# A change to a kernel

A Trainium2 kernel in raw Bass. Each change is traced through the code before it is run; then its result is given, and at the end why.

## The inputs

From the reference program:

~~~python
kernel_name = 'mk_lm_tower_d1_tok_ids256_r4_1782e4'
~~~

The reference program's inputs, by name, type and shape:

~~~text
x: int32 [64, 200]
L0_tok_item_emb: float32 [50001, 64]
L0_tok_pos_emb: float32 [200, 64]
L0_tok_ln0_w: float32 [64]
L0_tok_ln0_b: float32 [64]
L0_tok_cw: float32 [2, 101, 64, 2]
L0_tok_fln_w: float32 [2, 64]
L0_tok_fln_b: float32 [2, 64]
L0_tok_d1_w: float32 [2, 64, 256]
L0_tok_d1_b: float32 [2, 256]
L0_tok_d2_w: float32 [2, 256, 64]
L0_tok_d2_b: float32 [2, 64]
L0_tok_iln_w: float32 [2, 64]
L0_tok_iln_b: float32 [2, 64]
L0_attn_Wq: float32 [64, 512]
L0_attn_Wk: float32 [64, 512]
L0_attn_Wv: float32 [64, 512]
L0_attn_Wo: float32 [512, 64]
L0_ffn_Wr: float32 [64, 8]
L0_ffn_br: float32 [8]
L0_ffn_ln_g: float32 [8, 64]
L0_ffn_ln_b: float32 [8, 64]
L0_ffn_W1: float32 [8, 64, 256]
L0_ffn_b1: float32 [8, 256]
L0_ffn_W2: float32 [8, 256, 64]
L0_ffn_b2: float32 [8, 64]
~~~

## The kernel

This version passes the check below. Parts that the changes do not touch are left out, as marked.

~~~python
from contextlib import ExitStack
import concourse.bass as bass
from concourse import mybir
F32 = mybir.dt.float32
F16 = mybir.dt.float16
I32 = mybir.dt.int32
ALU = mybir.AluOpType
ACT = mybir.ActivationFunctionType
AX_X = mybir.AxisListType.X
RMAX = bass.bass_isa.ReduceOp.max
BATCH = 64
SEQ = 200
HID = 64
DFF = 256
HEADS = 8
EXPERTS = 8
EDIM = 256
LAYERS = 2
P = 128
S = SEQ // 2
TILES = 2 * BATCH
GT = 8
GROUPS = TILES // GT
# ... lines 24 to 29 stand in the diff
CSTEPS = HID // CH
EPS_TOK = 1e-12
EPS_LN = 1e-5
ds = bass.ds
# ... lines 34 to 38 left out
def first(g):
    return isinstance(g, int) and g == 0
# ... lines 41 to 61 left out
def build(nc, x, emb, pos, ln0_w, ln0_b, cw, fln_w, fln_b, d1_w, d1_b, d2_w, d2_b, iln_w, iln_b,
          wq, wk, wv, wo, wr, br, ln_g, ln_b, w1, b1, w2, b2, dft_re, dft_im, eye, selector, iota8,
          kern_dram, out):
    ctx = ExitStack()
    names = {}
    def sem(name):
        if name not in names:
            names[name] = ctx.enter_context(nc.semaphore(name))
        return names[name]
    def sb(stack, name, shape, dt=F32):
# ... lines 72 to 77 stand in the diff
        NHALF, PHALF = sb(ctx, "NHALF", [P, GT]), sb(ctx, "PHALF", [P, GT])
        EPS_T, EPS_L = sb(ctx, "EPS_T", [P, GT]), sb(ctx, "EPS_L", [P, GT])
        D1Z = sb(ctx, "D1Z", [P, LAYERS, 2, DFF])
# ... lines 81 to 92 stand in the diff
        W2S = sb(ctx, "W2S", [P, EXPERTS, 2, HID])
        B1S = sb(ctx, "B1S", [P, EXPERTS, 2])
        B2S = sb(ctx, "B2S", [P, EXPERTS])
        BR = sb(ctx, "BR", [S, EXPERTS])
        SEL = sb(ctx, "SEL", [P, EXPERTS, HID], F16)
        IOTA = sb(ctx, "IOTA", [S, EXPERTS])
        MX = sb(ctx, "MX", [P, 4])
        SC = sb(ctx, "SC", [P, 4])
        with ExitStack() as st:
# ... lines 102 to 107 left out
            GB = sb(st, "GB", [S, LAYERS, HID])
            CW0 = sb(st, "CW0", [S, LAYERS, HID, 2])
            KERN = sb(st, "KERN", [HID, LAYERS, LAGS])
            WX = sb(st, "WX", [HID, 3, HEADS * HID])
            WXT = sb(st, "WXT", [HID, 3, HEADS, 2, HID])
            WO = sb(st, "WO", [HID, HEADS, HID])
            AN = sb(st, "AN", [P, HEADS, HID])
            BN = sb(st, "BN", [P, HEADS, HID])
# ... lines 116 to 118 left out
            LB = sb(st, "LB", [HID, EXPERTS])
            WRN = sb(st, "WRN", [P, EXPERTS])
            MXP = sb(st, "MXP", [P, 4])
            INV = sb(st, "INV", [P, 4])
# ... lines 123 to 131 left out
            SS, RS, RT = (sb(st, f"n_{n}", [S, GT]) for n in ("SS", "RS", "RT"))
# ... lines 133 to 211 left out
            def _(pe):
# ... lines 213 to 228 left out
                for e in range(EXPERTS):
                    for c in range(2):
                        last = nc.tensor.matmul(B1P[:, e, c:c + 1], W1R[:, e, c * P:(c + 1) * P], LB[:, e:e + 1],
                                                start=True, stop=True)
                last.then_inc(sem("b1_done"), 1)
            @block.vector
# ... lines 235 to 258 stand in the diff
                nc.vector.tensor_copy(BN[:], BP_[:]).then_inc(sem("ab_copied"), 1)
                dve.wait_ge(sem("ab_copied"), 2)
                dve.wait_ge(sem("w1_scaled"), 1)
                flat = [AN[:].rearrange("p h d -> p (h d)"), BN[:].rearrange("p h d -> p (h d)"),
                        W1N[:].rearrange("p h d -> p (h d)"), WRN[:]]
# ... lines 264 to 287 stand in the diff
                    xv = xg.rearrange("s (b u) h -> s b u h", u=2)
                    nc.vector.tensor_tensor(xv, xv, POS[:].unsqueeze(1).broadcast_to([S, GT // 2, 2, HID]),
                                            ALU.add).then_inc(sem("pos_added"), 1)
# ... lines 291 to 295 left out
                def scale(g, b):
                    dve.wait_ge(sem("n_sq"), g + 1)
                    count = [NEWTON * g]
                    def link(ins):
                        ins.then_inc(sem("n_newton"), 1)
                        count[0] += 1
                        dve.wait_ge(sem("n_newton"), count[0])
# ... lines 303 to 305 left out
                    link(v.tensor_scalar(RS[:].bitcast(I32), SS[:].bitcast(I32), -0.5, float(0x5F3759DF), ALU.mult, ALU.add))
                    for _ in range(4):
                        link(v.tensor_tensor(RT[:], RS[:], RS[:], ALU.mult))
# ... lines 309 to 323 stand in the diff
                    YP = [pb(st, f"YP{l}_{i}", [S, CH, TILES]) for i in range(NT)]
                    block = st.enter_context(nc.Block())
# ... lines 326 to 361 left out
                with ExitStack() as st:
                    def two(name, shape, dt=F32):
                        return [sb(st, f"{name}{l}_{i}", shape, dt) for i in range(2)]
# ... lines 365 to 371 left out
                    PT = pb(st, f"f_PT{l}", [P, 512])
                    PH = [pb(st, f"f_PH{l}_{i}", [P, 512]) for i in range(4)]
                    PY = [pb(st, f"f_PY{l}_{i}", [P, 512]) for i in range(2)]
                    PR = pb(st, f"f_PR{l}", [S, GT, HID])
# ... lines 376 to 381 stand in the diff
                            nc.vector.reduce_sum(SUM[b][:, k, :], src, AX_X).then_inc(sem(f"f_sum{k}"), 1)
# ... lines 383 to 386 left out
                        def squares(k, g, b):
                            dve.wait_ge(sem(f"f_sq{k}"), gb + g + 1)
                            nc.vector.reduce_sum(SS[b][:, k, :], SQ[b][:, k], AX_X).then_inc(sem(f"f_ss{k}"), 1)
                        def scale(k, g, b, out_):
                            dve.wait_ge(sem(f"f_rs{k}"), gb + g + 1)
                            nc.vector.tensor_tensor(out_, CEN[b][:, k], RS[b][:, k, :].unsqueeze(2).broadcast_to([S, GT, HID]),
                                                    ALU.mult).then_inc(sem(f"f_norm{k}"), 1)
# ... lines 394 to 407 left out
                        def scale_out(g, b):
# ... lines 409 to 412 left out
                            scale(1, g, b, HB[b][:])
                            dve.wait_ge(sem("f_norm1"), gb + g + 1)
                            nc.vector.tensor_tensor(HB[b][:], HB[b][:], LASTW[:].unsqueeze(1).broadcast_to([S, GT, HID]),
# ... lines 416 to 423 stand in the diff
                    @block.scalar
                    def _(act):
                        def square(k, g, b):
                            act.wait_ge(sem(f"f_cen{k}"), gb + g + 1)
                            nc.scalar.activation(SQ[b][:, k], CEN[b][:, k], ACT.Square, scale=HID ** -0.5).then_inc(sem(f"f_sq{k}"), 1)
# ... lines 429 to 434 left out
                        def gelu(g, b):
                            if late(g):
                                act.wait_ge(sem("f_y"), gb + g - 1)
                            for i in range(4):
                                par, c = divmod(i, 2)
# ... lines 440 to 446 stand in the diff
                        def rstd(k, g, b):
                            pool.wait_ge(sem(f"f_ss{k}"), gb + g + 1)
                            nc.gpsimd.tensor_tensor(RS[b][:, k, :], SS[b][:, k, :], EPS_T[0:S, :], ALU.add).then_inc(sem(f"f_var{k}"), 1)
# ... lines 450 to 456 stand in the diff
                            pe.wait_ge(sem("f_norm0"), gb + g + 1)
                            if not first(g):
# ... lines 459 to 480 left out
                        def transpose_out(g, b):
                            pe.wait_ge(sem("f_r"), gb + g + 1)
                            if not first(g):
                                pe.wait_ge(sem("f_cen1"), gb + g)
                            for p in range(GT // 2):
# ... lines 486 to 492 stand in the diff
            SUM, SS, RS = two("a_SUM", [S, PT_]), two("a_SS", [S, PT_]), two("a_RS", [S, PT_])
# ... lines 494 to 504 stand in the diff
            block = st.enter_context(nc.Block())
            def exists(p):
# ... lines 507 to 512 stand in the diff
                    nc.vector.reduce_sum(SUM[b][:], tiles_of(p), AX_X).then_inc(sem("a_sum"), 1)
                    dve.wait_ge(sem("a_sum"), p + 1)
                    nc.vector.scalar_tensor_tensor(CEN[b][:], SUM[b][:].unsqueeze(2).broadcast_to([S, PT_, HID]),
                                                   -1.0 / HID, tiles_of(p), ALU.mult, ALU.add).then_inc(sem("a_cen"), 1)
                def squares(p, b):
                    dve.wait_ge(sem("a_sq"), p + 1)
                    nc.vector.reduce_sum(SS[b][:], SQ[b][:], AX_X).then_inc(sem("a_ss"), 1)
                def scale(p, b):
# ... lines 521 to 523 left out
                    nc.vector.tensor_tensor(XN[b][:], CEN[b][:].unsqueeze(2).broadcast_to([S, PT_, 2, HID]),
# ... lines 525 to 574 stand in the diff
                def rstd(p, b):
                    pool.wait_ge(sem("a_ss"), p + 1)
# ... lines 577 to 583 stand in the diff
                    act.wait_ge(sem("a_cen"), p + 1)
# ... lines 585 to 631 stand in the diff
                    last.then_inc(sem("a_xt"), 1)
                def values(p, b, i):
                    pe.wait_ge(sem("a_l2"), p + 1)
                    if not (isinstance(p, int) and p == 0 and i == 0):
                        pe.wait_ge(sem("a_u_sb"), p * PT_ + i)
# ... lines 637 to 661 stand in the diff
                                                    AT[h % 2][:, bb, jc * SEQ:(jc + 1) * SEQ],
                                                    start=(h == 0 and jc == 0), stop=(h == HEADS - 1 and jc == 1))
                    last.then_inc(sem("a_av"), 1)
                def transpose_out(p, b):
                    pe.wait_ge(sem("a_relu"), p + 1)
# ... lines 667 to 705 stand in the diff
            SUM, SS, RS, RV, VR = (two(f"m_{n}", [S, GT]) for n in ("SUM", "SS", "RS", "RV", "VR"))
            CEN, SQ, XN = two("m_CEN", [S, GT, HID]), two("m_SQ", [S, GT, HID]), two("m_XN", [S, GT, 2, HID])
            H2, L2 = two("m_H2", [P, 2, NC], F16), two("m_L2", [P, 2, NC], F16)
            LOG, EQ, OH1, OH2 = (sb(st, f"m_{n}", [S, GT, EXPERTS]) for n in ("LOG", "EQ", "OH1", "OH2"))
# ... lines 710 to 715 left out
            WT = two("m_WT", [P, 2, NC], F16)
# ... lines 717 to 719 left out
            ACC = two("m_ACC", [P, NC])
# ... lines 721 to 725 left out
            PY = pb(st, "m_PY", [P, 512])
            PW = pb(st, "m_PW", [P, 512])
# ... lines 728 to 730 left out
            def exists(g):
                return not isinstance(g, int) or 0 <= g < GROUPS
            @block.sync
            def _(sp):
                for g in range(GROUPS):
                    sp.wait_ge(sem("m_out"), g + 1)
# ... lines 737 to 743 stand in the diff
                nc.vector.memset(ZERO[:], 0.0).then_inc(sem("m_init"), 1)
                nc.vector.memset(ETILE[:], 2.718281828459045).then_inc(sem("m_init"), 1)
                nc.vector.tensor_copy(EYE16[:], EYE[0:S, 0:S]).then_inc(sem("m_init"), 1)
# ... lines 747 to 749 left out
                def centre(g, b):
                    nc.vector.reduce_sum(SUM[b][:], tiles_of(g), AX_X).then_inc(sem("m_sum"), 1)
                    dve.wait_ge(sem("m_sum"), g + 1)
                    nc.vector.scalar_tensor_tensor(CEN[b][:], SUM[b][:].unsqueeze(2).broadcast_to([S, GT, HID]),
                                                   -1.0 / HID, tiles_of(g), ALU.mult, ALU.add).then_inc(sem("m_cen"), 1)
                def squares(g, b):
                    dve.wait_ge(sem("m_sq"), g + 1)
                    nc.vector.reduce_sum(SS[b][:], SQ[b][:], AX_X).then_inc(sem("m_ss"), 1)
                def scale(g, b):
                    dve.wait_ge(sem("m_rs"), g + 1)
                    nc.vector.tensor_tensor(XN[b][:], CEN[b][:].unsqueeze(2).broadcast_to([S, GT, 2, HID]),
                                            RS[b][:].unsqueeze(2).unsqueeze(3).broadcast_to([S, GT, 2, HID]),
                                            ALU.mult).then_inc(sem("m_norm"), 1)
# ... lines 763 to 767 left out
                def route(g, b, part):
                    step = [NR * g + (0, 7, 13)[part]]
                    def link(ins):
                        ins.then_inc(sem("m_route"), 1)
                        step[0] = step[0] + 1
                        dve.wait_ge(sem("m_route"), step[0])
                    def bc(t):
                        return t[:].unsqueeze(2).broadcast_to([S, GT, EXPERTS])
# ... lines 776 to 788 left out
                    elif part == 1:
# ... lines 790 to 795 left out
                        v.tensor_tensor(DF[:], M2[:], M1[:], ALU.subtract).then_inc(sem("m_diff"), 1)
                    else:
                        dve.wait_ge(sem("m_exp"), g + 1)
# ... lines 799 to 813 stand in the diff
                    dve.wait_ge(sem("m_w"), n + 1)
                    nc.vector.tensor_copy(WBS[e % 2][:], PW[:, 0:NC]).then_inc(sem("m_wbs"), 1)
# ... lines 816 to 870 left out
                    def link(ins):
                        ins.then_inc(sem("m_stat"), 1)
                        step[0] = step[0] + 1
                        pool.wait_ge(sem("m_stat"), step[0])
# ... lines 875 to 882 left out
                    def link(ins):
                        ins.then_inc(sem("m_stat2"), 1)
                        step[0] = step[0] + 1
                        pool.wait_ge(sem("m_stat2"), step[0])
# ... lines 887 to 926 left out
                def square(g, b):
                    act.wait_ge(sem("m_cen"), g + 1)
                    nc.scalar.activation(SQ[b][:], CEN[b][:], ACT.Square, scale=HID ** -0.5).then_inc(sem("m_sq"), 1)
                def high(g, b):
                    act.wait_ge(sem("m_xt"), g + 1)
                    for i in range(2):
                        nc.scalar.copy(H2[b][:, i, :], PT[i][:, 0:NC]).then_inc(sem("m_h2"), 1)
# ... lines 934 to 1062 left out
    consts = {
        "dft_re": (fold * _np.cos(angle)).astype(_np.float32),
        "dft_im": (-fold * _np.sin(angle)).astype(_np.float32),
        "eye": _np.eye(P, dtype=_np.float32),
        "selector": sel,
        "iota8": (_np.arange(EXPERTS) - EXPERTS).astype(_np.float32),
# ... lines 1069 to 1079 left out
~~~

## The check

Each version is built for the chip and then run in the instruction-level simulator with its race detector on. The run must end, and the outputs must be finite and agree with the reference within bounds. A version can fail by a data race, a semaphore race, a deadlock, NaN or inf, wrong values, a read of memory that it has not written, or a refusal by the build. The simulator fills memory that was never written with NaN and refuses most reads of bytes that still belong to an earlier tile. The race detector takes semaphore waits and drains, with what follows from them, as order. Queue order serves between TensorE's matmuls and transposes, except in the row-tile case below; on another engine it does not order a compute instruction's write after an earlier compute instruction's read, whatever the distance. It also counts as data races, when nothing orders them, two engines on one PSUM bank and 32-partition quadrant, reads included; two matmuls from different row tiles of one tiling mode into one bank and quadrant; and two Pool instructions in which different Q7 cores both read or both write the same 16 partitions, the cores being counted from each operand's start partition. A wait on an engine's compute instruction covers its earlier compute instructions. Most reads of SBUF or PSUM bytes last written under another tensor's name are refused, padding included.

## Change 1, to the kernel above

~~~diff
--- before.py
+++ after.py
@@ -24,6 +24,7 @@
 NC = GT // 2 * S
 PT_ = 4
 PAIRS = BATCH // 2
+AHEAD = 2
 NBIN = SEQ // 2 + 1
 LAGS = SEQ + S
 CH = 4
@@ -72,6 +73,7 @@
         return stack.enter_context(nc.sbuf_tensor(name, shape, dt))
     def pb(stack, name, shape, dt=F32):
         return stack.enter_context(nc.psum_tensor(name, shape, dt))
+    zs = ExitStack()
     with ctx:
         X = sb(ctx, "X", [P, TILES, HID])
         EYE = sb(ctx, "EYE", [P, P])
@@ -81,12 +83,13 @@
         D2 = sb(ctx, "D2", [P, LAYERS, 2, HID])
         D1B = sb(ctx, "D1B", [P, LAYERS, 2])
         D2B = sb(ctx, "D2B", [P, LAYERS])
+        BSUM = sb(ctx, "BSUM", [P, HID])
         FW = sb(ctx, "FW", [P, LAYERS])
         FB = sb(ctx, "FB", [P, LAYERS])
         LASTW = sb(ctx, "LASTW", [S, HID])
         LASTB = sb(ctx, "LASTB", [S, HID])
         CBIAS = sb(ctx, "CBIAS", [S, LAYERS, HID])
-        AS = sb(ctx, "AS", [P, HEADS, P], F16)
+        AS = sb(ctx, "AS", [P, HEADS, HID], F16)
         BS = sb(ctx, "BS", [P, HEADS, HID], F16)
         W1S = sb(ctx, "W1S", [P, EXPERTS, EDIM], F16)
         WRS = sb(ctx, "WRS", [P, EXPERTS], F16)
@@ -235,24 +238,25 @@
             def _(dve):
                 nc.vector.memset(D1Z[:], 0.0).then_inc(sem("cleared"), 1)
                 for tile, value in ((NHALF, -0.5), (PHALF, 0.5), (EPS_T, EPS_TOK), (EPS_L, EPS_LN)):
-                    nc.vector.memset(tile[:], value).then_inc(sem("consts"), 1)
+                    nc.vector.memset(tile[:], value)
                 dve.wait_ge(sem("small_loads"), n_small)
+                count = [0]
+                def link(ins):
+                    ins.then_inc(sem("prepared"), 1)
+                    count[0] += 1
+                    dve.wait_ge(sem("prepared"), count[0])
                 for l in range(LAYERS):
                     dve.wait_ge(sem("kernel_summed"), l + 1)
-                    nc.vector.tensor_copy(KERN[:, l, :], KP[:, l, 0:LAGS]).then_inc(sem("k_a"), 1)
-                    dve.wait_ge(sem("k_a"), l + 1)
-                    nc.vector.tensor_scalar(KERN[:, l, S - 1:S], KERN[:, l, S - 1:S], 1.0, None,
-                                            ALU.add).then_inc(sem("k_b"), 1)
-                    dve.wait_ge(sem("k_b"), l + 1)
+                    link(nc.vector.tensor_copy(KERN[:, l, :], KP[:, l, 0:LAGS]))
+                    link(nc.vector.tensor_scalar(KERN[:, l, S - 1:S], KERN[:, l, S - 1:S], 1.0, None, ALU.add))
                     nc.vector.tensor_scalar(KERN[:, l, :], KERN[:, l, :], GAIN[:, l:l + 1], None,
                                             ALU.mult).then_inc(sem("kernel_ready"), 1)
-                    nc.vector.tensor_scalar(CBIAS[:, l, :], CW0[:, l, :, 0], 1.0, None, ALU.add).then_inc(sem("cb_a"), 1)
-                    dve.wait_ge(sem("cb_a"), l + 1)
-                    nc.vector.tensor_tensor(CBIAS[:, l, :], CBIAS[:, l, :], GB[:, l, :], ALU.mult).then_inc(sem("cb_b"), 1)
+                    link(nc.vector.tensor_scalar(CBIAS[:, l, :], CW0[:, l, :, 0], 1.0, None, ALU.add))
+                    nc.vector.tensor_tensor(CBIAS[:, l, :], CBIAS[:, l, :], GB[:, l, :], ALU.mult)
                 nc.vector.tensor_tensor(W1N[:], W1N[:], LG[:].unsqueeze(2).broadcast_to([P, EXPERTS, EDIM]),
                                         ALU.mult).then_inc(sem("w1_scaled"), 1)
                 dve.wait_ge(sem("b1_done"), 1)
-                nc.vector.tensor_tensor(B1S[:], B1S[:], B1P[:], ALU.add).then_inc(sem("b1_ready"), 1)
+                nc.vector.tensor_tensor(B1S[:], B1S[:], B1P[:], ALU.add)
                 dve.wait_ge(sem("a_done"), 1)
                 nc.vector.tensor_copy(AN[:], AP_[:]).then_inc(sem("ab_copied"), 1)
                 dve.wait_ge(sem("b_done"), 1)
@@ -264,24 +268,19 @@
                 for i, w in enumerate(flat):
                     nc.vector.reduce_max(MXP[:, i:i + 1], w, AX_X, apply_absolute_value=True).then_inc(sem("maxima"), 1)
                 dve.wait_ge(sem("max_all"), 1)
-                nc.vector.tensor_scalar(MX[:], MX[:], 1e-30, None, ALU.max).then_inc(sem("mx_guard"), 1)
-                dve.wait_ge(sem("mx_guard"), 1)
-                nc.vector.reciprocal(INV[:], MX[:]).then_inc(sem("mx_inv"), 1)
-                nc.vector.tensor_copy(SC[:], MX[:]).then_inc(sem("sc_a"), 1)
-                dve.wait_ge(sem("sc_a"), 1)
-                nc.vector.tensor_scalar(SC[:, 0:1], SC[:, 0:1], float(HID) ** 0.5, None, ALU.mult).then_inc(sem("sc_b"), 1)
-                dve.wait_ge(sem("mx_inv"), 1)
-                dst = [AS[:, :, 0:HID], BS[:], W1S[:], WRS[:]]
+                link(nc.vector.tensor_scalar(MX[:], MX[:], 1e-30, None, ALU.max))
+                nc.vector.tensor_copy(SC[:, 2:4], MX[:, 2:4])
+                nc.vector.tensor_scalar(SC[:, 0:1], MX[:, 0:1], 0.5 * float(HID) ** 0.5, None, ALU.mult)
+                nc.vector.tensor_scalar(SC[:, 1:2], MX[:, 1:2], 0.5, None, ALU.mult)
+                link(nc.vector.reciprocal(INV[:], MX[:]))
+                dst = [AS[:], BS[:], W1S[:], WRS[:]]
                 src = [AN[:], BN[:], W1N[:], WRN[:]]
                 for i in range(4):
-                    nc.vector.tensor_scalar(src[i], src[i], INV[:, i:i + 1], None, ALU.mult).then_inc(sem("normed"), 1)
-                    dve.wait_ge(sem("normed"), i + 1)
-                    nc.vector.tensor_copy(dst[i], src[i]).then_inc(sem("high"), 1)
-                    dve.wait_ge(sem("high"), i + 1)
-                    nc.vector.tensor_tensor(dst[i][HID:], src[i][HID:], dst[i][HID:], ALU.subtract).then_inc(sem("low"), 1)
-                dve.wait_ge(sem("low"), 4)
-                nc.vector.tensor_copy(AS[:, :, HID:], AS[:, :, 0:HID]).then_inc(sem("a_twice"), 1)
-                dve.wait_ge(sem("a_twice"), 1)
+                    link(nc.vector.tensor_scalar(src[i], src[i], INV[:, i:i + 1], None, ALU.mult))
+                    link(nc.vector.tensor_copy(dst[i], src[i]))
+                    nc.vector.tensor_tensor(dst[i][HID:], src[i][HID:], dst[i][HID:], ALU.subtract)
+                link(nc.vector.reduce_sum(BSUM[:], BN[:].rearrange("p h d -> p d h"), AX_X))
+                nc.vector.tensor_scalar(BSUM[:], BSUM[:], 0.5, None, ALU.mult)
                 def centre(g, b):
                     dve.wait_ge(sem(f"gathered{g}"), 16 * GT)
                     xg = X[0:S, g * GT:(g + 1) * GT, :]
@@ -309,15 +308,15 @@
                         link(v.scalar_tensor_tensor(RT[:], RT[:], -0.5, SS[:], ALU.mult, ALU.mult))
                         link(v.scalar_tensor_tensor(RS[:], RT[:], 1.5, RS[:], ALU.add, ALU.mult))
                     v.tensor_tensor(X[0:S, g * GT:(g + 1) * GT, :], CEN[b][:],
-                                    RS[:].unsqueeze(2).broadcast_to([S, GT, HID]), ALU.mult).then_inc(sem("n_out"), 1)
+                                    RS[:].unsqueeze(2).broadcast_to([S, GT, HID]), ALU.mult)
                 for g in range(GROUPS + 1):
                     if g < GROUPS:
                         centre(g, g % 2)
                     if g > 0:
                         scale(g - 1, (g - 1) % 2)
+        Z = sb(zs, "Z", [P, TILES, HID])
         for l in range(LAYERS):
             with ExitStack() as lay:
-                Z = sb(lay, f"Z{l}", [P, TILES, HID])
                 with ExitStack() as st:
                     NT = 4
                     T = [sb(st, f"T{l}_{i}", [S, CH, SEQ]) for i in range(NT)]
@@ -376,6 +375,7 @@
                     block = st.enter_context(nc.Block())
                     gb = l * GROUPS
                     last_layer = l == LAYERS - 1
+                    count = AHEAD if last_layer else GROUPS
                     @block.vector
                     def _(dve):
                         def centre(k, src, g, b):
@@ -416,8 +416,8 @@
                                                     ALU.mult).then_inc(sem("f_lastw"), 1)
                             dve.wait_ge(sem("f_lastw"), g + 1)
                             nc.vector.tensor_tensor(xg, HB[b][:], LASTB[:].unsqueeze(1).broadcast_to([S, GT, HID]),
-                                                    ALU.add).then_inc(sem("f_lastb"), 1)
-                        pipelined(dve, GROUPS, 2, [
+                                                    ALU.add)
+                        pipelined(dve, count, 2, [
                             (lambda g, b: centre(0, Z[0:S, ds(g * GT, GT), :], g, b), 0), (scale_in, 1), (residual, 2),
                             (lambda g, b: squares(0, g, b), 0), (centre_out, 2), (scale_out, 3),
                             (lambda g, b: squares(1, g, b), 2)])
@@ -440,7 +440,7 @@
                                 act.wait_ge(sem("f_h"), 4 * (gb + g) + i + 1)
                                 nc.scalar.activation(G[b][:, par, c, :], PH[i][:, 0:NC], ACT.Gelu,
                                                      bias=D1B[:, l, c:c + 1]).then_inc(sem("f_gelu"), 1)
-                        pipelined(act, GROUPS, 2, [(lambda g, b: square(0, g, b), 0), (affine, 1),
+                        pipelined(act, count, 2, [(lambda g, b: square(0, g, b), 0), (affine, 1),
                                                    (gelu, 1), (lambda g, b: square(1, g, b), 2)])
                     @block.gpsimd
                     def _(pool):
@@ -450,7 +450,7 @@
                             pool.wait_ge(sem(f"f_var{k}"), gb + g + 1)
                             nc.gpsimd.tensor_tensor(RS[b][:, k, :], RS[b][:, k, :], NHALF[0:S, 0:GT],
                                                     ALU.pow).then_inc(sem(f"f_rs{k}"), 1)
-                        pipelined(pool, GROUPS, 2, [(lambda g, b: rstd(0, g, b), 0), (lambda g, b: rstd(1, g, b), 2)])
+                        pipelined(pool, count, 2, [(lambda g, b: rstd(0, g, b), 0), (lambda g, b: rstd(1, g, b), 2)])
                     @block.tensor
                     def _(pe):
                         def transpose_in(g, b):
@@ -486,7 +486,7 @@
                                 last = nc.tensor.transpose(PR[:, 2 * p:2 * p + 2, :], R[b][:, p * S:(p + 1) * S],
                                                            EYE[:])
                             last.then_inc(sem("f_rt"), 1)
-                        pipelined(pe, GROUPS, 2, [(transpose_in, 1), (transpose_out, 2), (up, 1), (down, 1)])
+                        pipelined(pe, count, 2, [(transpose_in, 1), (transpose_out, 2), (up, 1), (down, 1)])
         with ExitStack() as st:
             def two(name, shape, dt=F32):
                 return [sb(st, f"{name}_{i}", shape, dt) for i in range(2)]
@@ -494,11 +494,21 @@
             CEN, SQ, XN = two("a_CEN", [S, PT_, HID]), two("a_SQ", [S, PT_, HID]), two("a_XN", [S, PT_, 2, HID])
             H2, L2 = two("a_H2", [P, NC], F16), two("a_L2", [P, NC], F16)
             U = two("a_U", [S, PT_, HEADS, HID])
-            TS = two("a_TS", [P, NC], F16)
+            TS = two("a_TS", [P, 2, NC], F16)
             AT = two("a_AT", [S, 2, NC])
             RO = two("a_RO", [P, SEQ])
-            PT = pb(st, "a_PT", [P, 512])
+            XS = two("a_XS", [P, 2])
+            CB = two("a_CB", [P, 1])
             PU = pb(st, "a_PU", [P, 512])
+            PT = PU
+            fSUM, fSS, fRS = (sb(st, f"x_{n}", [S, 2, GT]) for n in ("SUM", "SS", "RS"))
+            fCEN, fSQ = (sb(st, f"x_{n}", [S, 2, GT, HID]) for n in ("CEN", "SQ"))
+            fXN, fHB = (sb(st, f"x_{n}", [S, GT, HID]) for n in ("XN", "HB"))
+            fXT, fR = (sb(st, f"x_{n}", [P, NC]) for n in ("XT", "R"))
+            fG = sb(st, "x_G", [P, 4, NC])
+            PF = pb(st, "x_PF", [P, 512])
+            PFR = PF[0:S, :].rearrange("s (t h) -> s t h", h=HID)
+            L1 = LAYERS - 1
             PTT = pb(st, "a_PTT", [P, 512])
             PO = pb(st, "a_PO", [P, 512])
             PS = [pb(st, f"a_PS{i}", [P, 2, 512]) for i in range(2)]
@@ -507,6 +517,15 @@
                 return not isinstance(p, int) or 0 <= p < PAIRS
             def tiles_of(p):
                 return X[0:S, ds(p * PT_, PT_), :]
+            def grouped(eng, begin, main):
+                begin()
+                main(0)
+                with eng.Fori(1, GROUPS - AHEAD) as g:
+                    main(g)
+                for g in range(GROUPS - AHEAD, GROUPS):
+                    main(g)
+            def fed(g):
+                return not isinstance(g, int) or g + AHEAD < GROUPS
             @block.vector
             def _(dve):
                 def centre(p, b):
@@ -525,50 +544,98 @@
                                             RS[b][:].unsqueeze(2).unsqueeze(3).broadcast_to([S, PT_, 2, HID]),
                                             ALU.mult).then_inc(sem("a_norm"), 1)
                 def low(p, b):
-                    dve.wait_ge(sem("a_h2"), p + 1)
+                    dve.wait_ge(sem("a_h2"), 2 * p + 2)
                     nc.vector.tensor_tensor(L2[b][:], PT[:, 0:NC], H2[b][:], ALU.subtract).then_inc(sem("a_l2"), 1)
                 def values(p, b, i):
                     dve.wait_ge(sem("a_u"), p * PT_ + i + 1)
                     nc.vector.tensor_copy(U[b][:, i, :, :].rearrange("s h d -> s (h d)"),
                                           PU[0:S, :]).then_inc(sem("a_u_sb"), 1)
-                def query_low(n, k):
+                def query_low(n, h):
+                    own, other = slice((h % 2) * HID, (h % 2 + 1) * HID), slice((1 - h % 2) * HID, (2 - h % 2) * HID)
+                    ts = TS[h // 2 % 2]
                     dve.wait_ge(sem("a_tcast"), n + 1)
-                    nc.vector.tensor_tensor(TS[k][HID:, :], PTT[HID:, 0:NC], TS[k][HID:, :],
+                    nc.vector.tensor_tensor(ts[other, h % 2, :], PTT[own, 0:NC], ts[own, h % 2, :],
                                             ALU.subtract).then_inc(sem("a_tlow"), 1)
+                def feed_forward(g, k):
+                    v = nc.vector
+                    zg = Z[0:S, ds((g + AHEAD) * GT, GT), :]
+                    xg = X[0:S, ds((g + AHEAD) * GT, GT), :]
+                    def wide(t):
+                        return t.unsqueeze(2).broadcast_to([S, GT, HID])
+                    if k in (0, 10):
+                        i = k // 10
+                        src = (zg, PFR)[i]
+                        if i:
+                            dve.wait_ge(sem("x_rt"), g + 1)
+                        v.reduce_sum(fSUM[:, i, :], src, AX_X).then_inc(sem(f"x_sum{i}"), 1)
+                        dve.wait_ge(sem(f"x_sum{i}"), g + 1)
+                        v.scalar_tensor_tensor(fCEN[:, i], wide(fSUM[:, i, :]), -1.0 / HID, src, ALU.mult,
+                                               ALU.add).then_inc(sem(f"x_cen{i}"), 1)
+                    if k in (1, 11):
+                        i = k // 10
+                        dve.wait_ge(sem(f"x_sq{i}"), g + 1)
+                        v.reduce_sum(fSS[:, i, :], fSQ[:, i], AX_X).then_inc(sem(f"x_ss{i}"), 1)
+                    if k in (3, 13):
+                        i = k // 10
+                        dve.wait_ge(sem(f"x_rs{i}"), g + 1)
+                        v.tensor_tensor((fXN, fHB)[i][:], fCEN[:, i], wide(fRS[:, i, :]), ALU.mult).then_inc(sem(f"x_norm{i}"), 1)
+                    if k == 9:
+                        dve.wait_ge(sem("x_y"), g + 1)
+                        v.scalar_tensor_tensor(fR[:], PF[:, 0:NC], D2B[:, L1:L1 + 1], fXT[:], ALU.add,
+                                               ALU.add).then_inc(sem("x_r"), 1)
+                    if k == 14:
+                        dve.wait_ge(sem("x_norm1"), g + 1)
+                        v.tensor_tensor(fHB[:], fHB[:], LASTW[:].unsqueeze(1).broadcast_to([S, GT, HID]),
+                                        ALU.mult).then_inc(sem("x_w"), 1)
+                    if k == 15:
+                        dve.wait_ge(sem("x_w"), g + 1)
+                        v.tensor_tensor(xg, fHB[:], LASTB[:].unsqueeze(1).broadcast_to([S, GT, HID]),
+                                        ALU.add).then_inc(sem("x_b"), 1)
+                def constant(p, b):
+                    dve.wait_ge(sem("a_c"), p + 1)
+                    nc.vector.tensor_scalar(CB[b][:], PO[:, SEQ:SEQ + 1], SC[:, 1:2], None, ALU.mult).then_inc(sem("a_cb"), 1)
                 def add(p):
                     dve.wait_ge(sem("a_ot"), p + 1)
                     xv = tiles_of(p).rearrange("s (b u) d -> s u b d", u=2)
                     nc.vector.tensor_tensor(xv, xv, PU[0:S, 0:2 * P].rearrange("s (u b d) -> s u b d", u=2, b=2),
                                             ALU.add).then_inc(sem("a_added"), 1)
-                def begin(p, b):
-                    if first(p):
-                        centre(0, 0)
-                        squares(0, 0)
-                        scale(0, 0)
-                        low(0, 0)
-                        for i in range(PT_):
-                            values(0, 0, i)
-                        query_low(0, 0)
-                def main(p, b):
-                    nxt, nb = p + 1, 1 - b
-                    for h in range(HEADS):
-                        n = p * HEADS + h
-                        if h < HEADS - 1 or exists(nxt):
-                            query_low(n + 1, (h + 1) % 2)
-                        if h == 2 and exists(p - 1):
-                            add(p - 1)
-                        if exists(nxt):
-                            if h == 0:
-                                centre(nxt, nb)
-                            if h == 1:
-                                squares(nxt, nb)
+                def begin():
+                    centre(0, 0)
+                    squares(0, 0)
+                    scale(0, 0)
+                    low(0, 0)
+                    for i in range(PT_):
+                        values(0, 0, i)
+                    query_low(0, 0)
+                    query_low(1, 1)
+                def main(g):
+                    for b in range(2):
+                        p = 2 * g + b
+                        nxt, nb = p + 1, 1 - b
+                        for h in range(HEADS):
+                            n = p * HEADS + h
+                            if h < HEADS - 2 or exists(nxt):
+                                query_low(n + 2, (h + 2) % HEADS)
                             if h == 2:
-                                scale(nxt, nb)
-                            if h == 4:
-                                low(nxt, nb)
-                            if h >= 4:
-                                values(nxt, nb, h - 4)
-                pipelined(dve, PAIRS, 2, [(begin, 0), (main, 1)])
+                                constant(p, b)
+                            if h == 2 and exists(p - 1):
+                                add(p - 1)
+                            if exists(nxt):
+                                if h == 0:
+                                    if b and not first(g):
+                                        dve.wait_ge(sem("x_b"), g)
+                                    centre(nxt, nb)
+                                if h == 1:
+                                    squares(nxt, nb)
+                                if h == 2:
+                                    scale(nxt, nb)
+                                if h == 4:
+                                    low(nxt, nb)
+                                if h >= 4:
+                                    values(nxt, nb, h - 4)
+                            if fed(g):
+                                feed_forward(g, b * HEADS + h)
+                grouped(dve, begin, main)
                 add(PAIRS - 1)
             @block.gpsimd
             def _(pool):
@@ -577,7 +644,18 @@
                     nc.gpsimd.tensor_tensor(RS[b][:], SS[b][:], EPS_L[0:S, 0:PT_], ALU.add).then_inc(sem("a_var"), 1)
                     pool.wait_ge(sem("a_var"), p + 1)
                     nc.gpsimd.tensor_tensor(RS[b][:], RS[b][:], NHALF[0:S, 0:PT_], ALU.pow).then_inc(sem("a_rs"), 1)
-                pipelined(pool, PAIRS, 2, [(rstd, 0)])
+                def feed_forward(g, i):
+                    pool.wait_ge(sem(f"x_ss{i}"), g + 1)
+                    nc.gpsimd.tensor_tensor(fRS[:, i, :], fSS[:, i, :], EPS_T[0:S, :], ALU.add).then_inc(sem(f"x_var{i}"), 1)
+                    pool.wait_ge(sem(f"x_var{i}"), g + 1)
+                    nc.gpsimd.tensor_tensor(fRS[:, i, :], fRS[:, i, :], NHALF[0:S, :], ALU.pow).then_inc(sem(f"x_rs{i}"), 1)
+                def main(g):
+                    for b in range(2):
+                        if exists(2 * g + b + 1):
+                            rstd(2 * g + b + 1, 1 - b)
+                        if fed(g):
+                            feed_forward(g, b)
+                grouped(pool, lambda: rstd(0, 0), main)
             @block.scalar
             def _(act):
                 def square(p, b):
@@ -585,47 +663,73 @@
                     nc.scalar.activation(SQ[b][:], CEN[b][:], ACT.Square, scale=HID ** -0.5).then_inc(sem("a_sq"), 1)
                 def high(p, b):
                     act.wait_ge(sem("a_xt"), p + 1)
-                    nc.scalar.copy(H2[b][:], PT[:, 0:NC]).then_inc(sem("a_h2"), 1)
-                def query_high(n, k):
-                    act.wait_ge(sem("a_t"), n + 1)
-                    nc.scalar.copy(TS[k][:], PTT[:, 0:NC]).then_inc(sem("a_tcast"), 1)
-                def sigmoid(n, k):
+                    for bb in range(2):
+                        cols = slice(bb * SEQ, (bb + 1) * SEQ)
+                        nc.scalar.activation(H2[b][:, cols], PT[:, cols], ACT.Identity,
+                                             accum_out=XS[b][:, bb:bb + 1]).then_inc(sem("a_h2"), 1)
+                def query_high(pair, h):
+                    own = slice((h % 2) * HID, (h % 2 + 1) * HID)
+                    act.wait_ge(sem("a_t"), pair + 1)
+                    nc.scalar.copy(TS[h // 2 % 2][own, h % 2, :], PTT[own, 0:NC]).then_inc(sem("a_tcast"), 1)
+                def feed_forward(g, k):
+                    if k in (0, 10):
+                        i = k // 10
+                        act.wait_ge(sem(f"x_cen{i}"), g + 1)
+                        nc.scalar.activation(fSQ[:, i], fCEN[:, i], ACT.Square, scale=HID ** -0.5).then_inc(sem(f"x_sq{i}"), 1)
+                    if k == 4:
+                        act.wait_ge(sem("x_xt"), g + 1)
+                        nc.scalar.activation(fXT[:], PF[:, 0:NC], ACT.Identity, bias=FB[:, L1:L1 + 1],
+                                             scale=FW[:, L1:L1 + 1]).then_inc(sem("x_xt_sb"), 1)
+                    if 5 <= k <= 8:
+                        i = k - 5
+                        act.wait_ge(sem("x_h"), 4 * g + i + 1)
+                        nc.scalar.activation(fG[:, i, :], PF[:, 0:NC], ACT.Gelu,
+                                             bias=D1B[:, L1, i % 2:i % 2 + 1]).then_inc(sem("x_g"), 1)
+                def tanh(n, k):
                     act.wait_ge(sem("a_s"), n + 1)
                     if late(n):
                         act.wait_ge(sem("a_av"), n - 1)
-                    nc.scalar.activation(AT[k][:], PS[k][0:S, :, 0:NC], ACT.Sigmoid,
-                                         scale=SC[0:S, 0:1]).then_inc(sem("a_sig"), 1)
+                    nc.scalar.activation(AT[k][:], PS[k][0:S, :, 0:NC], ACT.Tanh,
+                                         scale=SC[0:S, 0:1]).then_inc(sem("a_tanh"), 1)
                 def relu(p, b):
                     act.wait_ge(sem("a_av"), (p + 1) * HEADS)
                     if late(p):
                         act.wait_ge(sem("a_ot"), p - 1)
-                    nc.scalar.activation(RO[b][:], PO[:, 0:SEQ], ACT.Relu, scale=SC[:, 1:2]).then_inc(sem("a_relu"), 1)
-                def begin(p, b):
-                    if first(p):
-                        square(0, 0)
-                        high(0, 0)
-                        query_high(0, 0)
-                def main(p, b):
-                    nxt, nb = p + 1, 1 - b
-                    for h in range(HEADS):
-                        n = p * HEADS + h
-                        if h < HEADS - 1 or exists(nxt):
-                            query_high(n + 1, (h + 1) % 2)
-                        if h == 4 and exists(nxt):
-                            high(nxt, nb)
-                        sigmoid(n, h % 2)
-                        if h == 0 and exists(p - 1):
-                            relu(p - 1, nb)
-                        if exists(nxt) and h == 0:
-                            square(nxt, nb)
-                pipelined(act, PAIRS, 2, [(begin, 0), (main, 1)])
+                    act.wait_ge(sem("a_cb"), p + 1)
+                    nc.scalar.activation(RO[b][:], PO[:, 0:SEQ], ACT.Relu, bias=CB[b][:], scale=SC[:, 1:2]).then_inc(sem("a_relu"), 1)
+                def begin():
+                    square(0, 0)
+                    high(0, 0)
+                    query_high(0, 0)
+                    query_high(0, 1)
+                def main(g):
+                    for b in range(2):
+                        p = 2 * g + b
+                        nxt, nb = p + 1, 1 - b
+                        for h in range(HEADS):
+                            n = p * HEADS + h
+                            k = b * HEADS + h
+                            if h < HEADS - 2 or exists(nxt):
+                                query_high(p * (HEADS // 2) + h // 2 + 1, (h + 2) % HEADS)
+                            if h == 4 and exists(nxt):
+                                high(nxt, nb)
+                            if fed(g) and 4 <= k <= 8:
+                                feed_forward(g, k)
+                            tanh(n, h % 2)
+                            if h == 0 and exists(p - 1):
+                                relu(p - 1, nb)
+                            if h == 0 and exists(nxt):
+                                square(nxt, nb)
+                            if fed(g) and k in (0, 10):
+                                feed_forward(g, k)
+                grouped(act, begin, main)
                 relu(PAIRS - 1, (PAIRS - 1) % 2)
             @block.tensor
             def _(pe):
                 def transpose_in(p, b):
                     pe.wait_ge(sem("a_norm"), p + 1)
                     if not first(p):
-                        pe.wait_ge(sem("a_l2"), p)
+                        pe.wait_ge(sem("a_u_sb"), p * PT_)
                     for i in range(PT_):
                         last = nc.tensor.transpose(PT[:, i * S:(i + 1) * S],
                                                    XN[b][:, i, :, :], EYE[0:S, 0:S])
@@ -637,25 +741,59 @@
                     cols = slice(i * S, (i + 1) * S)
                     nc.tensor.matmul(PU[0:S, :], H2[b][:, cols], BS[:], start=True, stop=False)
                     nc.tensor.matmul(PU[0:S, :], L2[b][:, cols], BS[:], start=False, stop=True).then_inc(sem("a_u"), 1)
-                def query(n, b, h):
-                    if not first(n):
-                        pe.wait_ge(sem("a_tlow"), n)
-                    nc.tensor.matmul(PTT[:, 0:NC], AS[:, h, :], H2[b][:], start=True, stop=False)
-                    nc.tensor.matmul(PTT[:, 0:NC], AS[:, h, :], L2[b][:], start=False, stop=True).then_inc(sem("a_t"), 1)
+                def query(pair, b, h):
+                    if not first(pair):
+                        pe.wait_ge(sem("a_tlow"), 2 * pair)
+                    w = AS[:, h:h + 2, :]
+                    nc.tensor.matmul(PTT[:, 0:NC], w, H2[b][:], start=True, stop=False)
+                    nc.tensor.matmul(PTT[:, 0:NC], w, L2[b][:], start=False, stop=True).then_inc(sem("a_t"), 1)
+                def feed_forward(g, k):
+                    if k == 3:
+                        pe.wait_ge(sem("x_norm0"), g + 1)
+                        if not first(g):
+                            pe.wait_ge(sem("x_cen1"), g)
+                        for p in range(GT // 2):
+                            last = nc.tensor.transpose(PF[:, p * S:(p + 1) * S], fXN[:, 2 * p:2 * p + 2, :], EYE[0:S, 0:S])
+                        last.then_inc(sem("x_xt"), 1)
+                    if 4 <= k <= 7:
+                        i = k - 4
+                        if i == 0:
+                            pe.wait_ge(sem("x_xt_sb"), g + 1)
+                        else:
+                            pe.wait_ge(sem("x_g"), 4 * g + i)
+                        nc.tensor.matmul(PF[:, 0:NC], D1Z[:, L1, i // 2, i % 2 * P:(i % 2 + 1) * P], fXT[:],
+                                         start=True, stop=True).then_inc(sem("x_h"), 1)
+                    if k == 8:
+                        pe.wait_ge(sem("x_g"), 4 * g + 4)
+                        for c in range(2):
+                            for par in range(2):
+                                last = nc.tensor.matmul(PF[par * HID:(par + 1) * HID, 0:NC], D2[:, L1, c, :],
+                                                        fG[:, 2 * par + c, :], start=(c == 0), stop=(c == 1))
+                        last.then_inc(sem("x_y"), 1)
+                    if k == 9:
+                        pe.wait_ge(sem("x_r"), g + 1)
+                        for p in range(GT // 2):
+                            last = nc.tensor.transpose(PFR[:, 2 * p:2 * p + 2, :], fR[:, p * S:(p + 1) * S], EYE[:])
+                        last.then_inc(sem("x_rt"), 1)
                 def scores(n, b, h):
                     pe.wait_ge(sem("a_tlow"), n + 1)
                     if late(n):
-                        pe.wait_ge(sem("a_sig"), n - 1)
+                        pe.wait_ge(sem("a_tanh"), n - 1)
                     for bb in range(2):
                         for jc in range(2):
                             cols = slice((2 * bb + jc) * S, (2 * bb + jc + 1) * S)
                             o = PS[h % 2][0:S, bb, jc * SEQ:(jc + 1) * SEQ]
-                            q = TS[h % 2][:, bb * SEQ:(bb + 1) * SEQ]
+                            q = TS[h // 2 % 2][:, h % 2, bb * SEQ:(bb + 1) * SEQ]
                             nc.tensor.matmul(o, H2[b][:, cols], q, start=True, stop=False)
                             last = nc.tensor.matmul(o, L2[b][:, cols], q, start=False, stop=True)
                     last.then_inc(sem("a_s"), 1)
+                def constant(p, b):
+                    for bb in range(2):
+                        last = nc.tensor.matmul(PO[bb * HID:(bb + 1) * HID, SEQ:SEQ + 1], BSUM[:], XS[b][:, bb:bb + 1],
+                                                start=True, stop=True)
+                    last.then_inc(sem("a_c"), 1)
                 def mix(n, b, h):
-                    pe.wait_ge(sem("a_sig"), n + 1)
+                    pe.wait_ge(sem("a_tanh"), n + 1)
                     for jc in range(2):
                         for bb in range(2):
                             last = nc.tensor.matmul(PO[bb * HID:(bb + 1) * HID, 0:SEQ], U[b][:, 2 * bb + jc, h, :],
@@ -667,39 +805,47 @@
                     for u in range(2):
                         last = nc.tensor.transpose(PU[0:S, u * P:(u + 1) * P], RO[b][:, u * S:(u + 1) * S], EYE[:])
                     last.then_inc(sem("a_ot"), 1)
-                def begin(p, b):
-                    if first(p):
-                        transpose_in(0, 0)
-                        for i in range(PT_):
-                            values(0, 0, i)
-                        query(0, 0, 0)
-                def main(p, b):
-                    nxt, nb = p + 1, 1 - b
-                    for h in range(HEADS):
-                        n = p * HEADS + h
-                        if h < HEADS - 1:
-                            query(n + 1, b, h + 1)
-                        elif exists(nxt):
-                            query(n + 1, nb, 0)
-                        scores(n, b, h)
-                        if h > 0:
+                def begin():
+                    transpose_in(0, 0)
+                    for i in range(PT_):
+                        values(0, 0, i)
+                    query(0, 0, 0)
+                def main(g):
+                    for b in range(2):
+                        p = 2 * g + b
+                        nxt, nb = p + 1, 1 - b
+                        for h in range(HEADS):
+                            n = p * HEADS + h
+                            if h % 2 == 0:
+                                pair = p * (HEADS // 2) + h // 2 + 1
+                                if h < HEADS - 2:
+                                    query(pair, b, h + 2)
+                                elif exists(nxt):
+                                    query(pair, nb, 0)
+                            scores(n, b, h)
+                            if h > 0:
+                                if h == 1 and exists(p - 1):
+                                    pe.wait_ge(sem("a_relu"), p)
+                                if h == 1:
+                                    constant(p, b)
+                                mix(n - 1, b, h - 1)
+                            elif exists(p - 1):
+                                mix(n - 1, nb, HEADS - 1)
                             if h == 1 and exists(p - 1):
-                                pe.wait_ge(sem("a_relu"), p)
-                            mix(n - 1, b, h - 1)
-                        elif exists(p - 1):
-                            mix(n - 1, nb, HEADS - 1)
-                        if h == 1 and exists(p - 1):
-                            transpose_out(p - 1, nb)
-                        if exists(nxt):
-                            if h == 3:
-                                transpose_in(nxt, nb)
-                            if h == 4 and exists(p - 1):
-                                pe.wait_ge(sem("a_added"), p)
-                            if h >= 4:
-                                values(nxt, nb, h - 4)
-                pipelined(pe, PAIRS, 2, [(begin, 0), (main, 1)])
+                                transpose_out(p - 1, nb)
+                            if exists(nxt):
+                                if h == 3:
+                                    if exists(p - 1):
+                                        pe.wait_ge(sem("a_added"), p)
+                                    transpose_in(nxt, nb)
+                                if h >= 4:
+                                    values(nxt, nb, h - 4)
+                            if fed(g):
+                                feed_forward(g, b * HEADS + h)
+                grouped(pe, begin, main)
                 mix(PAIRS * HEADS - 1, (PAIRS - 1) % 2, HEADS - 1)
                 transpose_out(PAIRS - 1, (PAIRS - 1) % 2)
+        zs.close()
         with ExitStack() as st:
             def two(name, shape, dt=F32):
                 return [sb(st, f"{name}_{i}", shape, dt) for i in range(2)]
@@ -737,7 +883,7 @@
                     sp.dma_start(out_v[:, g * GT:(g + 1) * GT, :], OUT[g % 2][:]).then_inc(sem(f"m_stored{g % 2}"), 16)
                 for b in range(2):
                     sp.wait_ge(sem(f"m_stored{b}"), 16 * (GROUPS // 2))
-            NR = 17
+            NR = 20
             @block.vector
             def _(dve):
                 nc.vector.memset(WP[:], 0.0).then_inc(sem("m_init"), 1)
@@ -799,15 +945,12 @@
                         link(v.tensor_scalar(WA[:], EX[:], 1.0, None, ALU.add))
                         link(v.reciprocal(WA[:], WA[:]))
                         link(v.tensor_tensor(WB_[:], EX[:], WA[:], ALU.mult))
-                        v.tensor_tensor(OH1[:], OH1[:], bc(WA), ALU.mult).then_inc(sem("m_oh1"), 1)
+                        link(v.tensor_tensor(OH1[:], OH1[:], bc(WA), ALU.mult))
                         link(v.tensor_tensor(OH2[:], OH2[:], bc(WB_), ALU.mult))
-                        dve.wait_ge(sem("m_oh1"), g + 1)
-                        v.tensor_tensor(WG[:], OH1[:], OH2[:], ALU.add).then_inc(sem("m_wg"), 1)
-                        dve.wait_ge(sem("m_wg"), g + 1)
+                        link(v.tensor_tensor(WG[:], OH1[:], OH2[:], ALU.add))
                         if not first(g):
                             dve.wait_ge(sem("m_wt_ps"), g)
-                        v.tensor_copy(WP[:, :, 0:EXPERTS], WG[:]).then_inc(sem("m_wphigh"), 1)
-                        dve.wait_ge(sem("m_wphigh"), g + 1)
+                        link(v.tensor_copy(WP[:, :, 0:EXPERTS], WG[:]))
                         v.tensor_tensor(WP[:, :, HID:HID + EXPERTS], WG[:], WP[:, :, 0:EXPERTS],
                                         ALU.subtract).then_inc(sem("m_wp"), 1)
                 def weigh(n, e):
~~~

### Trace

1. Diff, in order.
 - `AHEAD = 2` is added, and `zs` and `BSUM` appear. `AS` shrinks to `[P, HEADS, HID]`.
 - Preparation: many semaphores fold into `link` on `prepared`, the increments on `consts`, `b1_ready` and `n_out` go, `SC` is halved, and `BSUM` is formed.
 - `Z` becomes one tensor on `zs`, for both layers and the attention.
 - The last layer's feed-forward runs `count = 2` groups.
 - Attention: `TS` becomes `[P, 2, NC]`, and `XS`, `CB`, the `x_` buffers and bank `PF` are added. `PT = PU`.
 - DVE: `query_low` by parity and two heads ahead, `feed_forward`, `constant`, `grouped`.
 - Pool: `feed_forward`. ACT: `high` with `accum_out`, `query_high`, `tanh`, and a `relu` bias.
 - PE: `query` by pairs, `constant` into `PO[..., SEQ:SEQ+1]`, `feed_forward`.
 - Mixture: `NR = 20`, with the routing links on `m_route`.

2. Preparation. Each `link` waits for its own count, so `MX` is complete before `SC` and `INV` read it. `KERN` and `CBIAS` read back only linked writes. In the weight loop, `link(tensor_copy(dst, src))` orders the subtraction behind the copy. `BN` is scaled under a link before `reduce_sum` reads it, and `BSUM` is linked before the halving. Whether an omitted line waits on `consts` or `n_out` cannot be seen. Readers of `SC` and `BSUM` are in later blocks; the block's end code is not printed.

3. Algebra. sigmoid(z) = 0.5 + 0.5 tanh(z/2). `SC[:,0:1]` carries 0.5 · sqrt(64) and `SC[:,1:2]` carries 0.5, so both halves match. The 0.5 term needs the sum over heads and positions of U. `XS` holds position sums in both partition halves, and a contraction over 128 partitions counts them twice. `BSUM` has the factor 0.5 that undoes this. The values agree.

4. PSUM space. `PU`, `PF`, `PTT` and `PO` take four banks, and two `PS` of 2 banks take four. That is 8 of 8. In SBUF, `X` and `Z` take 32 KiB each, `U` 16 KiB, and the `x_` buffers about 24 KiB, which is far from the limit.

5. Is the paired query laid out properly? `AS[:, h:h+2, :]` is 128 columns, so the even head lands in `PTT[0:64]` and the odd one in `PTT[64:128]`. ACT copies `own` to `own`, and DVE writes the low part to `other`. DVE's two inputs are one PSUM tensor and one SBUF tensor, both starting at `own`. `H2` is equal in both halves, so the contraction gives high plus low. While DVE reads head 0's half, ACT may read head 1's half, which is other quadrants. The next pair waits for `a_tlow` at `2 * pair`. This holds.

6. `PO` and the new column. PE at h=1 waits `a_relu`, then runs `constant(p, b)` and `mix(n - 1, ...)` for head 0. The start flag clears bits and not data (the Trainium skill, PSUM page), so column 200 survives. The remaining question is who else touches the bank while DVE reads it through `PO[:, SEQ:SEQ + 1]`.

7. Take p = 0. DVE at h=2 first runs `query_low(4, 4)`, which needs `a_tcast` 5, which needs `a_t` 3. PE issues that pair query at its own h=2, after mix(0). So mix(0) precedes the DVE read. PE then continues at h=2 with `scores(2)`, waiting `a_tlow` 3, and `mix(1)`, waiting `a_tanh` 2. At h=3 it runs `scores(3)` on `a_tlow` 4, then mix(2). At h=4 it runs `scores(4)` on `a_tlow` 5, which DVE raises just before its `constant`, then mix(3).

8. Does any of those waits imply `a_cb`? `a_tanh` comes from ACT, whose `tanh` waits only for `a_s` and `a_av`. The only wait on `a_cb` is in `relu`, after all eight mixes. The first PE wait that DVE satisfies after `constant` is `a_tlow` 6, in `scores(5)`. So mix(1), mix(2) and mix(3) write `PO` columns 0 to 199 on partitions 0 to 127, with nothing ordering them against DVE's read of column 200 on the same partitions. The bytes differ, but the bank and quadrants coincide. The PSUM page says to guard by bank and quadrant, and the check counts exactly this pair. The same holds for p = 1, in the middle, and for p = 31.

9. Moving `query_low` two heads ahead changes another order. For p = 0, DVE at h=7 runs `query_low(9, 1)` and only then `values(1, 1, 3)`, which copies `PU` into `U[1][:, 3]`. PE for p = 1 at h=1 runs `scores(9)` on `a_tlow` 10, raised before that copy. Then `mix(8, 1, 0)` waits `a_tanh` 9 and reads `U[1][:, 3, 0, :]`. Is `a_u_sb` 8 awaited? PE waits on `a_u_sb` only in `values` and `transpose_in`, both later. `a_relu` 1 rests on `a_cb` 1, which is older than the copy. The feed-forward part at k = 8 waits for `x_g`, which ACT raises after `x_h`. Nothing covers the copy, so this is a second read-after-write race. `transpose_out(0, 0)` at that same h=1 also writes `PU` with no wait on that copy.

10. Does the shared `PT = PU` hold elsewhere? `transpose_in` at h=3 waits `a_added` p and `a_u_sb` `p * PT_`. `low` waits `a_h2` at `2 * p + 2`, so ACT has finished both halves before DVE reads the bank. `values` waits `a_l2`. Those close.

11. `PF` chain for g = 0. Transposes raise `x_xt`, ACT raises `x_xt_sb`, PE's matmul raises `x_h`, and ACT's Gelu raises `x_g`. The next matmul waits for `x_g` at `4 * g + i`. At k = 8 PE waits for the fourth, DVE raises `x_r`, and PE transposes again. `x_cen1` guards the next g. This single bank is handed over by waits each time.

12. Does the feed-forward supply groups in time? Group g+2 is written to `X` at k = 15 of trip g. Its first centring is at trip g+1, b = 1, h = 0, for p = 2g+4, after `x_b` g+1. The loop guard `dve.wait_ge(sem("x_b"), g)` is met. `fed` stops after g = 13, so 14 groups plus 2 make 16.

13. Routing. Part 2 starts at 13 and has the earlier links plus three more for `OH1`, `WG` and `WP`. The constant moves from 17 to 20, which agrees.

14. Weighing. No build refusal or deadlock emerged from the printed lines. The `PO` conflict comes first. It appears in the first pair, needs no unlucky timing for the order to be missing, and is a PE write against a DVE read of one bank. The unordered `U` read in the second pair is of the same kind. The forecast is a data race, reported on `PO` or `U`/`PU`.

Verdict before the run: it fails with a data race (chance of passing: 4 in 100).

### Result

The version failed with a data race.

~~~text
PsumBankConflict: PSUM bank conflict (core 0): DVE READ(a_PO) and the earlier PE WRITE(a_PO) both use PSUM bank 3, partitions 0-31, and nothing orders them: the earlier instruction is PE instruction #655 and engine DVE is only synchronized with PE instructions through #644.
Prior Instruction I-3663 :  PE Matmult out=[dt.float32@a_PO_set:[[512, 64], [1, 200]]] in=[dt.float32@a_AT_1_set+200:[[800, 100], [1, 200]], dt.float32@a_U_0_set+576:[[2048, 100], [1, 64]]] start_tensor_calc=False stop_tensor_calc=False tile_size=(128, 64) tile_position=(0, 0) 
Current Instruction I-2589 : DVE TensorScalarPtr wait:S[a_c]>=1 out=[dt.float32@a_CB_0_set:[[1, 128], [1, 1]]] in=[dt.float32@a_PO_set+200:[[512, 128], [1, 1]], dt.float32@SC_set+1:[[4, 128], [1, 1]]] op0=AluOpType.mult reverse0=False op1=AluOpType.bypass reverse1=False apply_transpose=False is_tensor_scalar_addr=False is_scalar_tensor_tensor=False is_tensor_tensor_scan=False negate_second_output=False  update:S[a_cb]++1
~~~

## Trying a fix

Step 8 found it: PE #655 is `mix(1)` (`a_U_0` +576, head 1), while DVE's `a_CB_0` read covers PE only through #644. PE must await `a_cb` before any mix; DVE's `constant` must move to h=1 to avoid deadlock. The same wait closes step 9.

~~~diff
--- before.py
+++ after.py
@@ -617,5 +617,5 @@
                             if h < HEADS - 2 or exists(nxt):
                                 query_low(n + 2, (h + 2) % HEADS)
-                            if h == 2:
+                            if h == 1:
                                 constant(p, b)
                             if h == 2 and exists(p - 1):
@@ -829,4 +829,5 @@
                                 if h == 1:
                                     constant(p, b)
+                                    pe.wait_ge(sem("a_cb"), p + 1)
                                 mix(n - 1, b, h - 1)
                             elif exists(p - 1):
~~~

Every mix of a pair now follows DVE's `PO` read. The wait also covers the last `values` copy, which stands earlier in DVE's queue, before `U` is read or `transpose_out` writes `PU`. The new risk is a cycle: DVE reaches `constant` after `query_low(n + 2)` at h=1, whose pair query PE issued at h=0, so none appears. Mixture code behind left-out lines has not been reached yet. Chance of passing: 79 in 100.

The patched version passed the check.

The run confirms that the two moves together clear the data race, within the simulator; the patched version was not run on a chip. Neither hunk was tested alone. The patch cures the fault and gives up letting `mix` for head 0 start before DVE's read. "PE must await `a_cb` before any mix" is too strong: a wait before `mix(1)` at h=2 orders `PO` with `constant` left in place. Step 9's order needs a wait before `mix` for head 0, such as this one or one on `a_u_sb`.

## Why change 1 failed

The bytes differ, but the deciding rule, given by the check and the PSUM page of the Trainium skill, goes by bank and 32-partition quadrant.

Before the change DVE did not read `PO`; ACT's `relu` did, and PE waited for `a_relu`. For `U` and `PU`, `query_low` ran one head ahead, so the `a_tlow` awaited in `scores` at h=1 was raised after the last copy.

On a chip an actual overlap raises `PSUM_COLLISION` and can spoil the read; whether this timing overlaps was not run.

The trace in hindsight. Steps 7 and 8 decided it, and the race that they name for mix(1) is the one reported.

Step 8: "The first PE wait that DVE satisfies after `constant` is `a_tlow` 6, in `scores(5)`" is false. For p = 0 it is `a_norm` 2, in `transpose_in` at h=3. For every p, `query` at h=4 also waits for `a_tlow` at 8p+6 before mix(3). So "mix(1), mix(2) and mix(3)" should be mix(1) and mix(2).

Step 7 omits that `query` wait before `scores(4)`.

Step 4: "about 24 KiB" is 22,080 bytes.

Step 9's unordered read of `U` follows from the code but is not in the message. The patched version orders it, and the write to `PU`, through `pe.wait_ge(sem("a_cb"), p + 1)`: DVE's `constant` for the pair stands behind the copy in its queue.

Step 14: the `U` read is "of the same kind" only in that an order is missing. It is a PE read of SBUF bytes that DVE writes, not a PE write against a DVE read of one PSUM bank.

Step 2 left its omitted lines open.

To carry over. When a small result is placed in unused columns of a PSUM bank that is still in use, list every access by another engine to the bank and quadrants from which it is read, and find the wait that orders each of them before or after that read. When a consumer is moved ahead of other work on its queue, recheck which waits had covered that work.
